# MoE combine: expert outputs scatter-added straight into the output tensor in DRAM, with ordering of the scatters taken from a slot table

A Trainium2 kernel in raw Bass, reviewed for correctness before it was run.

## The reference

~~~python
import numpy as np
import jax
import jax.numpy as jnp
def _softmax(x, axis=-1):
    return jax.nn.softmax(x, axis=axis)
def _gelu(x):
    return jax.nn.gelu(x, approximate=True)
def _silu(x):
    return jax.nn.silu(x)
def _sigmoid(x):
    return jax.nn.sigmoid(x)
def _layernorm(x, axis=-1, eps=1e-05):
    m = jnp.mean(x, axis=axis, keepdims=True)
    v = jnp.var(x, axis=axis, keepdims=True)
    return (x - m) / jnp.sqrt(v + eps)
def _scatter_add(tgt, idx, src, axis=0):
    return tgt.at[idx].add(src)
def _segment_sum(src, seg, n):
    return jax.ops.segment_sum(src, seg, n)
kernel_name = 'mk_seq_preln_d1_jaxref_r8_fcc31f'
def setup_inputs(seed: int=0):
    np.random.seed(seed)
    _w = jnp.asarray
    def _L0_attn_setup():
        import jax, jax.numpy as jnp
        import numpy as np
        B, T, C = (64, 32, 128)
        N_HEAD, HEAD_SIZE, KV_RANK = (16, 64, 128)
        BLOCK_SIZE = 32
        key = jax.random.key(seed)
        ks = jax.random.split(key, 5)
        HD = N_HEAD * HEAD_SIZE
        def init(k, shape):
            fan_in = shape[0]
            bound = 1.0 / np.sqrt(fan_in)
            return jax.random.uniform(k, shape, jnp.float32, -bound, bound)
        return {'x': jax.random.normal(ks[0], (B, T, C), jnp.float32), 'w_kv_down': init(ks[1], (C, KV_RANK)), 'w_kv_up': init(ks[2], (KV_RANK, 2 * HD)), 'w_q': init(ks[3], (C, HD)), 'w_out': init(ks[4], (HD, C))}
    _L0_attn_in = _L0_attn_setup()
    def _L0_ffn_setup():
        import jax, jax.numpy as jnp
        import numpy as np
        D_MODEL = 128
        HIDDEN = 512
        NUM_EXPERTS = 8
        TOP_K = 2
        DEPTH = 12
        DEPTH_SCALE = 1.0 / np.sqrt(DEPTH)
        key = jax.random.key(seed)
        k_x, k_r, k_g, k_u, k_d = jax.random.split(key, 5)
        s_in = 1.0 / np.sqrt(D_MODEL)
        s_hid = 1.0 / np.sqrt(HIDDEN)
        return {'x': jax.random.normal(k_x, (2, 256, D_MODEL), dtype=jnp.float32), 'Wr': jax.random.normal(k_r, (D_MODEL, NUM_EXPERTS), dtype=jnp.float32) * s_in, 'Wg': jax.random.normal(k_g, (NUM_EXPERTS, D_MODEL, HIDDEN), dtype=jnp.float32) * s_in, 'Wu': jax.random.normal(k_u, (NUM_EXPERTS, D_MODEL, HIDDEN), dtype=jnp.float32) * s_in, 'Wd': jax.random.normal(k_d, (NUM_EXPERTS, HIDDEN, D_MODEL), dtype=jnp.float32) * s_hid}
    _L0_ffn_in = _L0_ffn_setup()
    _d = {'L0_attn_x': _L0_attn_in['x'], 'L0_attn_w_kv_down': _L0_attn_in['w_kv_down'], 'L0_attn_w_kv_up': _L0_attn_in['w_kv_up'], 'L0_attn_w_q': _L0_attn_in['w_q'], 'L0_attn_w_out': _L0_attn_in['w_out'], 'L0_ffn_Wr': _L0_ffn_in['Wr'], 'L0_ffn_Wg': _L0_ffn_in['Wg'], 'L0_ffn_Wu': _L0_ffn_in['Wu'], 'L0_ffn_Wd': _L0_ffn_in['Wd']}
    _x0 = _d['L0_attn_x']
    _d['L0_attn_x'] = jax.random.normal(jax.random.fold_in(jax.random.key(seed), 1), (8, 512, 128), dtype=_x0.dtype)
    del _x0
    return _d
def reference(L0_attn_x, L0_attn_w_kv_down, L0_attn_w_kv_up, L0_attn_w_q, L0_attn_w_out, L0_ffn_Wr, L0_ffn_Wg, L0_ffn_Wu, L0_ffn_Wd):
    def _L0_attn_ref(x, w_kv_down, w_kv_up, w_q, w_out):
        import jax, jax.numpy as jnp
        import numpy as np
        B, T, C = (64, 32, 128)
        N_HEAD, HEAD_SIZE, KV_RANK = (16, 64, 128)
        BLOCK_SIZE = 32
        Bx, Tx, Cx = x.shape
        HD = N_HEAD * HEAD_SIZE
        latent_kv = x @ w_kv_down
        kv = latent_kv @ w_kv_up
        k, v = (kv[..., :HD], kv[..., HD:])
        k = k.reshape(Bx, Tx, N_HEAD, HEAD_SIZE)
        v = v.reshape(Bx, Tx, N_HEAD, HEAD_SIZE)
        q = (x @ w_q).reshape(Bx, Tx, N_HEAD, HEAD_SIZE)
        scale = HEAD_SIZE ** (-0.5)
        att = jnp.einsum('bqhd,bkhd->bhqk', q, k) * scale
        causal = jnp.tril(jnp.ones((Tx, Tx), dtype=bool))
        att = jnp.where(causal, att, -jnp.inf)
        att = jax.nn.softmax(att, axis=-1)
        y = jnp.einsum('bhqk,bkhd->bqhd', att, v)
        y = y.reshape(Bx, Tx, HD)
        return y @ w_out
    def _L0_ffn_ref(x, Wr, Wg, Wu, Wd):
        import jax, jax.numpy as jnp
        import numpy as np
        D_MODEL = 128
        HIDDEN = 512
        NUM_EXPERTS = 8
        TOP_K = 2
        DEPTH = 12
        DEPTH_SCALE = 1.0 / np.sqrt(DEPTH)
        B, T, C = x.shape
        flat_x = x.reshape(-1, C)
        logits = flat_x @ Wr
        top_vals, top_idx = jax.lax.top_k(logits, TOP_K)
        rw = jax.nn.softmax(top_vals.astype(jnp.float32), axis=-1).astype(x.dtype)
        combine = jnp.sum(rw[..., None] * jax.nn.one_hot(top_idx, NUM_EXPERTS, dtype=x.dtype), axis=1)
        g = jnp.einsum('nc,ech->neh', flat_x, Wg)
        u = jnp.einsum('nc,ech->neh', flat_x, Wu)
        h = jax.nn.silu(g) * u
        eo = jnp.einsum('neh,ehc->nec', h, Wd) * DEPTH_SCALE
        out = jnp.einsum('ne,nec->nc', combine, eo)
        return out.reshape(B, T, C)
    x = L0_attn_x
    x = x + _L0_attn_ref(_layernorm(x, axis=-1), L0_attn_w_kv_down, L0_attn_w_kv_up, L0_attn_w_q, L0_attn_w_out)
    x = x + _L0_ffn_ref(_layernorm(x, axis=-1), L0_ffn_Wr, L0_ffn_Wg, L0_ffn_Wu, L0_ffn_Wd)
    return x
_drawn_inputs = setup_inputs
def setup_inputs(seed=0):
    import zlib
    import numpy as np
    out = dict(_drawn_inputs(seed))
    spreads = {}
    factors = {'L0_attn_w_q': 6.597}
    for name, (base, spread) in spreads.items():
        noise = np.random.default_rng([zlib.crc32(name.encode()), seed]).standard_normal(out[name].shape)
        drawn = base * np.exp(spread * noise) if base else spread * noise
        out[name] = jnp.asarray(drawn.astype(out[name].dtype))
    for name, factor in factors.items():
        out[name] = (out[name] * factor).astype(out[name].dtype)
    return out
~~~

## The kernel before

This version passed the check below.

Parts that the change does not touch are left out, as marked.

~~~python
from contextlib import ExitStack
import numpy as np
import concourse.bass as bass
from concourse import mybir
F32 = mybir.dt.float32
F32R = mybir.dt.float32r
BF16 = mybir.dt.bfloat16
I32 = mybir.dt.int32
U32 = mybir.dt.uint32
ALU = mybir.AluOpType
ACT = mybir.ActivationFunctionType
AX = mybir.AxisListType
P = 128
B, T, C = 8, 512, 128
NT = T // P
NH, HD = 16, 64
NP = NH // 2
R = 128
NTOK = B * T
TILES = NTOK // P
RING = 4
E, HID, K = 8, 512, 2
HC = HID // P
STEPS = B * NP
REGION = NTOK
XB = 4
FILLS = NP
ORDER = [1, 0, 2, 3]
POS = {i: k for k, i in enumerate(ORDER)}
ROW = C + 2
SLOTS = (NTOK * K + E * (P - 1)) // P
TURNS, LEFT = divmod(SLOTS, RING)
SCALE = HD ** -0.5
DEPTH_SCALE = 12 ** -0.5
EPS = 1e-5
MASKED = -1e30
BIG = 3e38
RANK_COL, TOTAL_COL = 64, 128
def seen(eng, sem, count):
    if not isinstance(count, int) or count > 0:
        eng.wait_ge(sem, count)
def before(m, q):
    return (m, q - 1) if q else (m - 1, RING - 1)
def after(m, q):
    return (m, q + 1) if q < RING - 1 else (m + 1, 0)
def layer(nc, x, w_down, w_up, w_q, w_out, Wr, Wg, Wu, Wd, out):
    ctx = ExitStack()
    with ctx:
        def sb(name, shape, dt=F32):
            return ctx.enter_context(nc.sbuf_tensor(name, shape, dt))
        def sem(name):
            return ctx.enter_context(nc.semaphore(name))
        rows_dram = nc.dram_tensor("routed_rows", [E * REGION, ROW], F32).ap()
        expert_dram = nc.dram_tensor("expert_out", [K * NTOK, C], F32).ap()
        X = sb("X", [P, TILES, C])
        XT = sb("XT", [P, 2, NTOK], F32R)
        Wb = sb("Wb", [P, E, 1024], F32R)
        Wo_sb = sb("Wo_sb", [P, NP, C])
        W_ffn = sb("W_ffn", [P, E, 2 * HID])
        W_dn = sb("W_dn", [P, E, HC, C])
        prob = sb("prob", [P, 2 * 1280])
        PT = sb("PT", [P, 2, NT, NT, P])
        qk_sb = sb("qk_sb", [P, 2, T])
# ... lines 64 to 86 left out
        ones_bf = sb("ones_bf", [P, P], BF16)
        const_i = sb("const_i", [P, P], I32)
        expert_id = sb("expert_id", [P, NT, E])
        slot_id = sb("slot_id", [P, SLOTS])
        dest = sb("dest", [P, K, NT])
        logit = sb("logit", [P, NT, E])
# ... lines 93 to 99 left out
        weight = sb("weight", [P, K, NT])
        base = sb("base", [P, E])
        pos = sb("pos", [P, NT, E])
        picked = sb("picked", [P, K, NT, E])
        row_f = sb("row_f", [P, K, NT])
        row_i = sb("row_i", [P, K, NT], I32)
        count = sb("count", [1, E])
        count_i = sb("count_i", [1, E], I32)
        tiles_of = sb("tiles_of", [1, E])
        ends = sb("ends", [1, E])
        jump = sb("jump", [1, E])
        past, jumps = (prob[0:1, o:o + SLOTS * (E - 1)].rearrange("p (j e) -> p j e", e=E - 1) for o in (0, T))
        table_f = sb("table_f", [1, 2, SLOTS])
        table = sb("table", [1, 2, SLOTS], I32)
        gate_v = sb("gate_v", [P, 1], I32)
        gate_p = sb("gate_p", [P, RING + 1])
        meta_w = sb("meta_w", [P, RING])
        meta_row = sb("meta_row", [P, RING], I32)
        up_hi = Wb[:, :, :]
        up_lo = XT[:, :, :].rearrange("p a n -> p (a n)").rearrange("p (e n) -> p e n", e=E)
        x_in_tile = [routed[:, 0, q, :] for q in range(RING)]
        xT_tile = [xT_sb[:, q, :, :] for q in range(2)]
        silu_sb = [prob[:, q * T:(q + 1) * T] for q in range(2)]
        h_sb = [prob[:, (2 + q) * T:(3 + q) * T] for q in range(2)]
        hT_sb = [outT, xn2T]
        eo_sb = [prob[:, 4 * T + q * C:4 * T + (q + 1) * C] for q in range(2)]
        back = W_ffn[:, :, :].rearrange("p e n -> p (e n)").rearrange("p (k t c) -> p k t c", k=K, c=C)
        w_up_sb = W_ffn[:, 0:2, :].rearrange("p a n -> p (a n)")
        w_q_sb = W_ffn[:, 2, :]
        w_down_sb = W_ffn[:, 4, 0:R]
        Wq, Wk, Wv = ([Wb[:, a, :] for a in blocks] for blocks in ((2, 3), (6, 7), (0, 4)))
        low_ps = ctx.enter_context(nc.psum_tensor("low_ps", [P, 2 * T], F32))
        mid_ps = ctx.enter_context(nc.psum_tensor("mid_ps", [P, 2 * T], F32))
        top_ps = ctx.enter_context(nc.psum_tensor("top_ps", [P, 2 * T], F32))
        out_ps = ctx.enter_context(nc.psum_tensor("out_ps", [P, T], F32))
        post_ps = ctx.enter_context(nc.psum_tensor("post_ps", [P, T], F32))
# ... lines 136 to 139 left out
        SCATTER_EARLY, SCATTER_LATE = {7: 0, 8: 2, 1: 4}, {7: 1, 8: 3, 1: 5, 2: 6, 3: 7}
        SPLIT_HI = [1, 5, 0, 4, 2, 6, 3, 7]
        SPLIT_AT = {2: 1, 3: 2, 5: 3, 6: 4, 7: 5, 8: 8}
        def scores_at(i, h):
            ps, o = [(mid_ps, 384), (low_ps, 0), (mid_ps, 0), (top_ps, 0)][i]
            return ps[:, h * T + o:h * T + o + P * (i + 1)]
        def p_pair(i):
            o = P * i * (i + 1)
            return prob[:, o:o + 2 * P * (i + 1)].rearrange("p (h k) -> p h k", h=2)
        def p_at(i, h):
            o = 128 * i * (i + 1) + h * 128 * (i + 1)
            return prob[:, o:o + 128 * (i + 1)]
        def pt_ps(i):
            w = P * (i + 1)
            if i == 1:
                return low_ps[:, 0:2 * w].rearrange("p (h j q) -> p h j q", h=2, q=P)
            ps, o = {0: (top_ps, 384), 2: (top_ps, 0), 3: (low_ps, 0)}[i]
            return ps[:, :].rearrange("p (h n) -> p h n", h=2)[:, :, o:o + w].rearrange("p h (j q) -> p h j q", q=P)
        def pt_sb(i):
            return PT[:, :, 0:i + 1, i, :]
        def chunk_of(n):
            return n // NP, (n % NP) // NT, n % NT
        x_in = [sem(f"x_in{k}") for k in range(B)]
        w_in = sem("w_in")
        wo_in = sem("wo_in")
        consts = sem("consts")
        S = {n: sem(n) for n in (
            "stats_a", "aggr_a", "rstd_a", "xn_done", "xT_ready", "xThi_done", "xTlo_done",
            "wdT_ready", "wdT_copied", "kv_ready", "whi_done", "wlo_done",
            "qk_ready", "qk_copied", "v_ready", "v_copied", "s_ready", "max_done", "exp_done", "inv_done", "norm_done",
            "t0_ready", "t1_ready", "t2_ready", "t3_ready", "t0_copied", "t1_copied", "t2_copied", "t3_copied",
            "y_ready", "y_copied", "out_ready",
            "outT_copied", "outT_ready", "x2_done", "stats2", "rstd2", "xn2_done", "xn2T_ready", "xn2T_copied", "rows_copied",
            "logits_ready", "routing", "chosen_done", "gap_done", "gap_exp_done", "ranks_ready", "rows_done", "rows_written", "dest_done", "base_set", "gated",
            "wr_in", "zero_tile", "ffn_up_in", "ffn_down_in", "table_done", "tabling", "split_hi", "split_lo",
            "x_tile_in0", "x_tile_in1", "x_tile_in2", "x_tile_in3", "x_tile_T", "x_hi", "x_lo", "meta_done", "g_ready", "u_ready", "silu_done", "h_done",
            "hT_ready", "hT_copied", "eo_ready", "eo_done", "eo_out0", "eo_out1", "eo_out2", "eo_out3", "added", "stored")}
        back_in = [sem(f"back_in{k}") for k in range(4)]
        block = ctx.enter_context(nc.Block())
        @block.sync
        def _(sp):
            def load_x(b):
                sp.dma_start(X[:, b * NT:(b + 1) * NT, :],
                             x[b * T:(b + 1) * T, :].rearrange("(t p) c -> p t c", p=P)).then_inc(x_in[b], 16)
            load_x(0)
            sp.dma_start(w_down_sb, w_down).then_inc(w_in, 16)
            sp.dma_start(w_up_sb, w_up).then_inc(w_in, 16)
            sp.dma_start(w_q_sb, w_q).then_inc(w_in, 16)
            load_x(1)
            sp.dma_start(Wo_sb[:, :, :], w_out.rearrange("(g d) c -> d g c", d=P)).then_inc(wo_in, 16)
            for b in range(2, B):
                load_x(b)
            sp.dma_start(Wr_sb[:, :], Wr).then_inc(S["wr_in"], 16)
            sp.wait_ge(S["wlo_done"], 3)
            for e in range(E):
                sp.dma_start(W_ffn[:, e, 0:HID], Wg[e, :, :]).then_inc(S["ffn_up_in"], 16)
                sp.dma_start(W_ffn[:, e, HID:2 * HID], Wu[e, :, :]).then_inc(S["ffn_up_in"], 16)
            sp.wait_ge(S["rows_written"], 16 * FILLS)
            for e in range(E):
                sp.dma_start(W_dn[:, e, :, :], Wd[e, :, :].rearrange("(h p) c -> p h c", p=P)).then_inc(S["ffn_down_in"], 16)
            sp.wait_ge(S["table_done"], 1)
            sp.wait_ge(S["rows_written"], 16 * (K * NT * B + FILLS))
            def load_tile(m, q):
                j = RING * m + q
                row = nc.sync.value_load(table[0:1, 1, bass.ds(j, 1)], min_val=0, max_val=E * REGION - P)
                src = rows_dram[bass.ds(nc.sync.snap(row), P), :]
                seen(sp, S["meta_done"], 2 * (j - RING + 1))
                sp.dma_start(x_in_tile[q], src).then_inc(S[f"x_tile_in{q}"], 16)
            for q in range(RING):
                load_tile(0, q)
            with sp.Fori(1, TURNS) as m:
                for q in range(RING):
                    load_tile(m, q)
            for q in range(LEFT):
                load_tile(TURNS, q)
            for q in range(RING):
                sp.wait_ge(S[f"eo_out{q}"], 16 * (TURNS + (q < LEFT)))
            n = TILES // 4
            for k in range(4):
                for a in range(K):
                    r = a * NTOK + k * n * P
                    sp.dma_start(back[:, a, k * n:(k + 1) * n, :],
                                 expert_dram[r:r + n * P, :].rearrange("(t p) c -> p t c", p=P)).then_inc(back_in[k], 16)
            for k in range(4):
                sp.wait_ge(S["added"], 2 * k + 2)
                sp.dma_start(out[k * n * P:(k + 1) * n * P, :].rearrange("(t p) c -> p t c", p=P),
                             X[:, k * n:(k + 1) * n, :]).then_inc(S["stored"], 16)
            sp.wait_ge(S["stored"], 64)
        @block.gpsimd
        def _(pool):
            nc.gpsimd.memset(ident[:, :], 0.0).then_inc(consts, 1)
            nc.gpsimd.memset(mask[:, :], 0.0).then_inc(consts, 1)
            nc.gpsimd.memset(power[:, :], -0.5).then_inc(consts, 1)
            nc.gpsimd.memset(eps[:, :], EPS)
            nc.gpsimd.memset(W_dn[:, :, :, :].rearrange("p e h c -> p (e h c)")[:, 0:8 * ROW], 0.0).then_inc(S["zero_tile"], 1)
            pool.wait_ge(consts, 2)
            nc.gpsimd.affine_select(out=ident[:, :], in_=ident[:, :], compare_op=ALU.not_equal, fill=1.0,
                                    base=0, pattern=[[-1, P]], channel_multiplier=1).then_inc(consts, 1)
            nc.gpsimd.affine_select(out=mask[:, T - P:T], in_=mask[:, T - P:T], compare_op=ALU.is_ge, fill=MASKED,
                                    base=0, pattern=[[-1, P]], channel_multiplier=1).then_inc(consts, 1)
            nc.gpsimd.memset(before_bf[:, :], 0.0).then_inc(consts, 1)
            nc.gpsimd.memset(ones_bf[:, :], 1.0).then_inc(consts, 1)
            pool.wait_ge(consts, 7)
            nc.gpsimd.affine_select(out=before_bf[:, :], in_=before_bf[:, :], compare_op=ALU.is_ge, fill=1.0,
                                    base=0, pattern=[[-1, P]], channel_multiplier=1).then_inc(consts, 1)
            nc.gpsimd.iota(const_i[:, 0:NT * E], pattern=[[0, NT], [1, E]], base=0, channel_multiplier=0).then_inc(consts, 1)
            pool.wait_ge(consts, 9)
            nc.gpsimd.tensor_copy(expert_id[:, :, :].rearrange("p t e -> p (t e)"), const_i[:, 0:NT * E]).then_inc(consts, 1)
            pool.wait_ge(consts, 10)
            nc.gpsimd.iota(const_i[:, 0:SLOTS], pattern=[[1, SLOTS]], base=0, channel_multiplier=0).then_inc(consts, 1)
            pool.wait_ge(consts, 11)
            nc.gpsimd.tensor_copy(slot_id[:, :], const_i[:, 0:SLOTS]).then_inc(consts, 1)
            pool.wait_ge(consts, 12)
            nc.gpsimd.iota(const_i[:, 0:K * NT], pattern=[[NTOK, K], [P, NT]], base=1 - T, channel_multiplier=1).then_inc(consts, 1)
            pool.wait_ge(consts, 13)
            nc.gpsimd.tensor_copy(dest[:, :, :].rearrange("p k t -> p (k t)"), const_i[:, 0:K * NT]).then_inc(consts, 1)
            pool.wait_ge(consts, 5)
            def pre_rstd(b):
                seen(pool, S["aggr_a"], NT * b + NT)
                nc.gpsimd.tensor_tensor(rstd_a[:, :], mv_a[:, :, 1], eps[:, :], ALU.add).then_inc(S["rstd_a"], 1)
                seen(pool, S["rstd_a"], 2 * b + 1)
                nc.gpsimd.tensor_tensor(rstd_a[:, :], rstd_a[:, :], power[:, :], ALU.pow).then_inc(S["rstd_a"], 1)
            def norm(n, i):
                seen(pool, S["inv_done"], NT * n + POS[i] + 1)
                nc.gpsimd.tensor_tensor(p_pair(i), p_pair(i),
                                        row_inv[:, i, :].unsqueeze(2).to_broadcast([P, 2, P * (i + 1)]),
                                        ALU.mult).then_inc(S["norm_done"], 1)
            def post_rstd(b):
                seen(pool, S["stats2"], 8 * b + 8)
                nc.gpsimd.tensor_tensor(rstd[:, 0:NT], mv[:, 0:NT, 1], eps[:, :], ALU.add).then_inc(S["rstd2"], 1)
                seen(pool, S["rstd2"], 2 * b + 1)
                nc.gpsimd.tensor_tensor(rstd[:, 0:NT], rstd[:, 0:NT], power[:, 0:NT], ALU.pow).then_inc(S["rstd2"], 1)
            def post_scatter(b, first, end):
                if first == 0:
                    seen(pool, S["rows_done"], b + 1)
                    nc.gpsimd.tensor_tensor(gate_p[:, RING:RING + 1], eps[:, 0:1], eps[:, 0:1], ALU.add)
                for k, t in [(k, t) for k in range(K) for t in range(NT)][first:end]:
                    nc.gpsimd.indirect_dma_start(
                        out=rows_dram, out_offset=bass.IndirectOffsetOnAxis(ap=row_i[:, k, t:t + 1], axis=0),
                        in_=routed[:, k, t, :], in_offset=None).then_inc(S["rows_written"], 16)
            def scatter_at(post, k, part):
                b = post if k > 6 else post - 1
                if b >= 0:
                    post_scatter(b, part, part + 1)
            def fill(k):
                n = E * REGION // P // 8 // FILLS
                nc.gpsimd.dma_start(
                    rows_dram.rearrange("(k p a r) c -> k p a (r c)", k=FILLS, p=P, a=n)[k, :, :, :],
                    W_dn[:, :, :, :].rearrange("p e h c -> p (e h c)")[:, 0:8 * ROW].unsqueeze(1).to_broadcast([P, n, 8 * ROW])
                    ).then_inc(S["rows_written"], 16)
            def step(n, k, pre=None, post=None, fills=False):
                if n:
                    norm(n - 1, 3)
                if pre is not None and k == 2:
                    pre_rstd(pre)
                if post is not None and k == 3:
                    post_rstd(post)
                if post is not None and k in SCATTER_EARLY:
                    scatter_at(post, k, SCATTER_EARLY[k])
                norm(n, 1)
                if fills and k < FILLS:
                    fill(k)
                norm(n, 0)
                if post is not None and k in SCATTER_LATE:
                    scatter_at(post, k, SCATTER_LATE[k])
                norm(n, 2)
            pre_rstd(0)
            pool.wait_ge(S["zero_tile"], 1)
            for k in range(NP + 1):
                step(k, k, pre=1, fills=True)
            pool.wait_ge(S["rows_written"], 16 * FILLS)
            for m in range(1, B - 1):
                for k in range(1, NP + 1):
                    step(NP * m + k, k, pre=m + 1, post=m - 1)
            for k in range(1, NP):
                step(NP * (B - 1) + k, k, post=B - 2)
            norm(STEPS - 1, 3)
            post_scatter(B - 2, 2, 8)
            post_rstd(B - 1)
            post_scatter(B - 1, 0, 8)
            def scatter_tile(m, q):
                j = RING * m + q
                seen(pool, S["eo_done"], j + 1)
                nc.gpsimd.tensor_tensor(gate_p[:, q:q + 1], eps[:, 0:1], eps[:, 0:1], ALU.add)\
                    .then_inc(S["gated"], 1)
                nc.gpsimd.indirect_dma_start(
                    out=expert_dram, out_offset=bass.IndirectOffsetOnAxis(ap=meta_row[:, q:q + 1], axis=0),
                    in_=eo_sb[q % 2], in_offset=None, bounds_check=K * NTOK - 1, oob_is_err=False).then_inc(S[f"eo_out{q}"], 16)
            for q in range(RING):
                scatter_tile(0, q)
            with pool.Fori(1, TURNS) as m:
                for q in range(RING):
                    scatter_tile(m, q)
            for q in range(LEFT):
                scatter_tile(TURNS, q)
        @block.scalar
        def _(act):
# ... lines 337 to 358 left out
            def v_copy(n, half, t, bank=0):
                seen(act, S["v_ready"], n + 1)
                nc.scalar.activation(v_sb[:, half, t, :], mid_ps[:, bank * T:(bank + 1) * T], ACT.Copy).then_inc(S["v_copied"], 1)
            def step(n, k, cur=True, prev=True, nxt=True, pre=None, post=None, v=True):
                if post is not None and k == 1:
                    post_out(post)
# ... lines 365 to 383 left out
            def split_weights(k):
                act.wait_ge(S["ffn_up_in"], 32 * E)
                for e in SPLIT_HI[SPLIT_AT.get(k - 1, SPLIT_AT.get(k - 2, 0)):SPLIT_AT[k]]:
                    if e in (0, 4):
                        act.wait_ge(S["v_ready"], B * NP)
                    if e in (2, 3, 6, 7):
                        act.wait_ge(S["qk_ready"], STEPS)
                    nc.scalar.activation(up_hi[:, e, :], W_ffn[:, e, :], ACT.Copy).then_inc(S["split_hi"], 1)
            def post_out(b):
                seen(act, S["out_ready"], NP * (b + 1))
# ... lines 394 to 435 left out
            def tile_hT(m, q):
                j = RING * m + q
                seen(act, S["hT_ready"], j + 1)
                seen(act, S["eo_ready"], j - 1)
                nc.scalar.activation(hT_sb[q % 2][:, :], out_ps[:, :], ACT.Copy).then_inc(S["hT_copied"], 1)
            def turn(m, q, first=False, last=False, drain=False):
                if not last and not drain:
                    tile_xT(*after(m, q))
# ... lines 444 to 457 left out
        def _(dve):
            dve.wait_ge(consts, 5)
            def pre_stats(b):
                dve.wait_ge(x_in[b], 16)
# ... lines 462 to 467 left out
            def pre_norm(b):
                seen(dve, S["rstd_a"], 2 * b + 2)
                for t in range(NT):
                    nc.vector.tensor_scalar(xn_sb[:, t, :], X[:, NT * b + t, :],
                                            mv_a[:, t, 0:1], rstd_a[:, t:t + 1], ALU.subtract, ALU.mult).then_inc(S["xn_done"], 1)
            def pre_lo(b):
                seen(dve, S["xThi_done"], b + 1)
# ... lines 475 to 499 left out
            def y_copy(n):
                seen(dve, S["y_ready"], n + 1)
                nc.vector.tensor_copy(y_sb[:, :], y_ps).then_inc(S["y_copied"], 1)
            def step(n, k, cur=True, prev=True, pre=None, post=None):
                if cur:
                    maxes(n, 1)
# ... lines 506 to 535 left out
            def split_weights(k):
                for e in SPLIT_HI[SPLIT_AT.get(k - 1, SPLIT_AT.get(k - 2, 0)):SPLIT_AT[k]]:
                    dve.wait_ge(S["split_hi"], SPLIT_HI.index(e) + 1)
                    nc.vector.tensor_tensor(up_lo[:, e, :], W_ffn[:, e, :], up_hi[:, e, :].bitcast(F32), ALU.subtract)\
                        .then_inc(S["split_lo"], 1)
            def post_x2(b):
                seen(dve, S["outT_ready"], b + 1)
                xs = X[:, 4 * b:4 * b + 4, :].rearrange("p a c -> p (a c)")
                nc.vector.tensor_tensor(xs, post_ps[:, :], xs, ALU.add).then_inc(S["x2_done"], 1)
                seen(dve, S["x2_done"], b + 1)
                nc.vector.tensor_scalar(dest[:, :, :], dest[:, :, :], float(T), None, ALU.add).then_inc(S["dest_done"], 1)
                for t in range(NT):
                    nc.vector.bn_stats(stats[:, t, :], X[:, 4 * b + t, :])\
                        .then_inc(S["stats2"], 1)
                seen(dve, S["stats2"], 8 * b + 4)
                for t in range(NT):
                    nc.vector.bn_aggr(mv[:, t, :], stats[:, t, :]).then_inc(S["stats2"], 1)
            def post_xn2(b):
                seen(dve, S["rstd2"], 2 * b + 2)
                seen(dve, S["rows_written"], 16 * (K * NT * b + FILLS))
                for t in range(NT):
                    nc.vector.tensor_scalar(routed[:, 0, t, 0:C], X[:, 4 * b + t, :],
                                            mv[:, t, 0:1], rstd[:, t:t + 1], ALU.subtract, ALU.mult).then_inc(S["xn2_done"], 1)
            ROUTING = 21
            def post_choose(b):
                def made(k):
                    seen(dve, S["routing"], ROUTING * b + k)
                def sig(ins):
                    ins.then_inc(S["routing"], 1)
                seen(dve, S["logits_ready"], b + 1)
                sig(nc.vector.tensor_copy(logit[:, :, :].rearrange("p t e -> p (t e)"), post_ps[:, 0:NT * E]))
                for t in range(NT):
                    sig(nc.vector.max(top[:, t, :], post_ps[:, t * E:(t + 1) * E]))
                made(5)
                nc.vector.tensor_tensor(gap[:, :], top[:, :, 1], top[:, :, 0], ALU.subtract).then_inc(S["gap_done"], 1)
# ... lines 571 to 581 left out
            def post_rows(b):
# ... lines 583 to 606 left out
                nc.vector.tensor_copy(routed[:, :, :, C + 1], dest[:, :, :]).then_inc(S["rows_done"], 1)
            nc.vector.tensor_scalar(base[:, :], expert_id[:, 0, :], float(REGION), None, ALU.mult).then_inc(S["base_set"], 1)
            dve.wait_ge(S["base_set"], 1)
            step(0, 0, prev=False)
# ... lines 611 to 625 left out
            tabled = [0]
            def tab(ins):
                tabled[0] += 1
                ins.then_inc(S["tabling"], 1)
                dve.wait_ge(S["tabling"], tabled[0])
            tab(nc.vector.scalar_tensor_tensor(count[:, :], expert_id[0:1, 0, :], float(-REGION), base[0:1, :], ALU.mult, ALU.add))
            tab(nc.vector.tensor_scalar(count_i[:, :], count[:, :], float(P - 1), None, ALU.add))
            tab(nc.vector.tensor_single_scalar(count_i[:, :], count_i[:, :], 7, op=ALU.arith_shift_right))
            tab(nc.vector.tensor_copy(tiles_of[:, :], count_i[:, :]))
            tab(nc.vector.tensor_copy(ends[:, :], tiles_of[:, :]))
            for e in range(1, E):
                tab(nc.vector.tensor_tensor(ends[:, e:e + 1], ends[:, e - 1:e], ends[:, e:e + 1], ALU.add))
            tab(nc.vector.tensor_scalar(jump[:, :], tiles_of[:, :], float(-P), float(REGION), ALU.mult, ALU.add))
            shape = [1, SLOTS, E - 1]
            tab(nc.vector.tensor_tensor(past[:, :, :], slot_id[0:1, :].unsqueeze(2).to_broadcast(shape),
                                        ends[:, 0:E - 1].unsqueeze(1).to_broadcast(shape), ALU.is_ge))
            tab(nc.vector.tensor_tensor(jumps[:, :, :], past[:, :, :], jump[:, 0:E - 1].unsqueeze(1).to_broadcast(shape), ALU.mult))
            tab(nc.vector.tensor_reduce(table_f[:, 0, :], past[:, :, :], AX.X, ALU.add))
            tab(nc.vector.tensor_reduce(table_f[:, 1, :], jumps[:, :, :], AX.X, ALU.add))
            tab(nc.vector.scalar_tensor_tensor(table_f[:, 1, :], slot_id[0:1, :], float(P), table_f[:, 1, :], ALU.mult, ALU.add))
            tab(nc.vector.tensor_scalar(table_f[:, 1, :], table_f[:, 1, :], float(E * REGION - P), None, ALU.min))
            nc.vector.tensor_copy(table[:, :, :], table_f[:, :, :]).then_inc(S["table_done"], 1)
            def tile_xT(m, q):
                j = RING * m + q
                seen(dve, S["x_hi"], j + 1)
                nc.vector.tensor_tensor(xT_tile[q % 2][:, 1, :], post_ps[:, 0:P], xT_tile[q % 2][:, 0, :].bitcast(F32), ALU.subtract)\
                    .then_inc(S["x_lo"], 1)
            def tile_meta(m, q):
                j = RING * m + q
                seen(dve, S[f"x_tile_in{q}"], 16 * (m + 1))
                seen(dve, S["gated"], j - RING + 1)
                seen(dve, S[f"eo_out{q}"], 16 * m)
                nc.vector.tensor_copy(meta_w[:, q:q + 1], x_in_tile[q][:, C:C + 1]).then_inc(S["meta_done"], 1)
                nc.vector.tensor_scalar(meta_row[:, q:q + 1], x_in_tile[q][:, C + 1:C + 2], -1.0, None, ALU.add)\
                    .then_inc(S["meta_done"], 1)
            def tile_h(m, q):
                j = RING * m + q
                seen(dve, S["silu_done"], j + 1)
                seen(dve, S["u_ready"], j + 1)
                seen(dve, S["hT_ready"], j - 1)
                nc.vector.tensor_tensor(h_sb[q % 2], u_ps[q % 2], silu_sb[q % 2], ALU.mult).then_inc(S["h_done"], 1)
            def tile_eo(m, q):
                j = RING * m + q
                seen(dve, S["eo_ready"], j + 1)
                seen(dve, S["meta_done"], 2 * (j + 1))
                seen(dve, S[f"eo_out{(q - 2) % RING}"], 16 * (m + 1) if q >= 2 else 16 * m)
                nc.vector.tensor_scalar(eo_sb[q % 2], eo_ps[q % 2], meta_w[:, q:q + 1], None, ALU.mult).then_inc(S["eo_done"], 1)
            def turn(m, q, first=False, last=False, drain=False):
                if not last and not drain:
                    tile_xT(*after(m, q))
                    tile_meta(*after(m, q))
                if not drain:
                    tile_h(m, q)
                if not first:
                    tile_eo(*before(m, q))
            tile_xT(0, 0)
            tile_meta(0, 0)
            for q in range(RING):
                turn(0, q, first=(q == 0))
            with dve.Fori(1, TURNS) as m:
                for q in range(RING):
                    turn(m, q)
            for q in range(LEFT):
                turn(TURNS, q, last=(q == LEFT - 1))
            turn(TURNS, LEFT, drain=True)
            n = TILES // 4
            for k in range(4):
                xs = X[:, k * n:(k + 1) * n, :]
                dve.wait_ge(back_in[k], 32)
                nc.vector.tensor_tensor(xs, back[:, 0, k * n:(k + 1) * n, :], xs, ALU.add).then_inc(S["added"], 1)
                dve.wait_ge(S["added"], 2 * k + 1)
                nc.vector.tensor_tensor(xs, back[:, 1, k * n:(k + 1) * n, :], xs, ALU.add).then_inc(S["added"], 1)
        @block.tensor
        def _(pe):
            pe.wait_ge(consts, 5)
            pe.wait_ge(w_in, 48)
            nc.tensor.transpose(post_ps[:, 0:P], w_down_sb, ident[:, :]).then_inc(S["wdT_ready"], 1)
            pe.wait_ge(S["wdT_copied"], 1)
            for ps, o in ((top_ps, 0), (mid_ps, NH * HD)):
                for a in range(2):
                    last = nc.tensor.matmul(ps[:, a * T:(a + 1) * T], wdT[:, :], w_up_sb[:, o + a * T:o + (a + 1) * T], start=True, stop=True)
                last.then_inc(S["kv_ready"], 1)
            def passes(dst, ws, vs, start, stop, **kw):
                nc.tensor.matmul(dst, ws[0], vs[0], start=start, stop=False, **kw)
                nc.tensor.matmul(dst, ws[1], vs[0], start=False, stop=False, **kw)
                return nc.tensor.matmul(dst, ws[0], vs[1], start=False, stop=stop, **kw)
            def pre_T(b, x2=0):
                seen(pe, S["xn_done"], NT * b + NT)
                seen(pe, S["x2_done"], x2)
                for t in range(NT):
                    last = nc.tensor.transpose(post_ps[:, t * P:(t + 1) * P], xn_sb[:, t, :], ident[:, :])
# ... lines 717 to 724 left out
            def v_chunk(n, b, half, t, bank=0):
                seen(pe, S["xTlo_done"], b + 1)
                passes(mid_ps[:, bank * T:(bank + 1) * T], [XT[:, a, b * T + t * P:b * T + (t + 1) * P] for a in range(2)],
                       [w[:, half * T:(half + 1) * T] for w in Wv], True, True).then_inc(S["v_ready"], 1)
            def scores(n, i):
                if i == 1:
# ... lines 731 to 742 left out
                last.then_inc(S["s_ready"], 1)
            def transposes(n, i, cur=True):
                seen(pe, S["norm_done"], NT * n + POS[i] + 1)
                if i == 3 and cur:
# ... lines 747 to 768 left out
            def project_out(n, pair):
                seen(pe, S["y_copied"], n + 1)
                nc.tensor.matmul(out_ps[:, :], Wo_sb[:, pair, :], y_sb[:, :], start=(pair == 0), stop=(pair == NP - 1),
                                 skip_group_check=True).then_inc(S["out_ready"], 1)
            def step(m, k, cur=True, prev=True, nxt=True, pre=None, post=None, v=True):
                n = NP * m + k
                if cur:
# ... lines 776 to 863 left out
            def tile_xT(m, q):
                j = RING * m + q
                seen(pe, S[f"x_tile_in{q}"], 16 * (m + 1))
                seen(pe, S["x_lo"], j)
                nc.tensor.transpose(post_ps[:, 0:P], x_in_tile[q][:, 0:C], ident[:, :]).then_inc(S["x_tile_T"], 1)
            def tile_up(j, q, e, half):
                dst, o = (g_ps[q % 2], 0) if half == 0 else (u_ps[q % 2], HID)
# ... lines 871 to 879 left out
            def tile_hT(m, q):
# ... lines 881 to 883 left out
                for k in range(HC):
                    last = nc.tensor.transpose(out_ps[:, k * P:(k + 1) * P], h_sb[q % 2][:, k * P:(k + 1) * P], ident[:, :])
                last.then_inc(S["hT_ready"], 1)
            def tile_down(m, q, e):
                j = RING * m + q
                seen(pe, S["hT_copied"], j + 1)
                seen(pe, S["eo_done"], j - 1)
                for k in range(HC):
                    last = nc.tensor.matmul(eo_ps[q % 2], hT_sb[q % 2][:, k * P:(k + 1) * P],
                                            W_dn[:, bass.ds(e, 1), k, :].rearrange("p a c -> p (a c)"),
                                            start=(k == 0), stop=(k == HC - 1))
                last.then_inc(S["eo_ready"], 1)
            expert_reg = [nc.tensor.alloc_register(f"expert{q}") for q in range(RING)]
            def load_expert(m, q):
                nc.tensor.reg_load(expert_reg[q], table[0:1, 0, bass.ds(RING * m + q, 1)])
            def expert(q):
                return nc.tensor.snap(expert_reg[q], min_val=0, max_val=E - 1)
            def turn(m, q, first=False, last=False, drain=False):
                if not last and not drain:
                    tile_xT(*after(m, q))
# ... lines 904 to 912 left out
                if not first:
                    tile_down(*before(m, q), expert((q - 1) % RING))
            pe.wait_ge(S["table_done"], 1)
            pe.wait_ge(S["split_lo"], E)
            pe.wait_ge(S["ffn_down_in"], 16 * E)
            load_expert(0, 0)
            tile_xT(0, 0)
            for q in range(RING):
                turn(0, q, first=(q == 0))
            with pe.Fori(1, TURNS) as m:
                for q in range(RING):
                    turn(m, q)
            for q in range(LEFT):
                turn(TURNS, q, last=(q == LEFT - 1))
            turn(TURNS, LEFT, drain=True)
_INS = {"L0_attn_x": (NTOK, C), "L0_attn_w_kv_down": None, "L0_attn_w_kv_up": None, "L0_attn_w_q": None,
        "L0_attn_w_out": None, "L0_ffn_Wr": None, "L0_ffn_Wg": None, "L0_ffn_Wu": None, "L0_ffn_Wd": None}
def kernel(**inputs):
    import concourse.bacc as bacc
    from concourse.bass_utils import run_bass_kernel_spmd
    nc = bacc.Bacc("TRN2", target_bir_lowering=False, num_devices=1)
    arrays, args = {}, []
    for name, shape in _INS.items():
        a = np.ascontiguousarray(inputs[name])
        a = a.reshape(shape) if shape else a
        arrays[f"in_{name}"] = a
        args.append(nc.dram_tensor(f"in_{name}", a.shape, mybir.dt.from_np(a.dtype), kind="ExternalInput").ap())
    args.append(nc.dram_tensor("out_0", (NTOK, C), F32, kind="ExternalOutput").ap())
    layer(nc, *args)
    r = run_bass_kernel_spmd(nc, [arrays], core_ids=[0])
    return r.results[0]["out_0"].reshape(B, T, C)
~~~

## The change

The old version scattered weighted expert rows to a scratch DRAM tensor, read both copies of each token back and added them to the residual. This version stores the residual into `out` as each batch finishes and lets the GpSimd indirect DMA accumulate expert rows onto it, which removes the read-back tail. Tiles of one expert hold distinct tokens and may overlap in flight. A third table row makes a tile wait for its predecessor when the expert changes, and padding rows go to 128 spare rows after the tokens.

~~~diff
--- before.py
+++ after.py
@@ -35,8 +35,9 @@
 EPS = 1e-5
 MASKED = -1e30
 BIG = 3e38
 RANK_COL, TOTAL_COL = 64, 128
+FAR = 2 * NTOK
 def seen(eng, sem, count):
     if not isinstance(count, int) or count > 0:
         eng.wait_ge(sem, count)
 def before(m, q):
@@ -49,10 +50,9 @@
         def sb(name, shape, dt=F32):
             return ctx.enter_context(nc.sbuf_tensor(name, shape, dt))
         def sem(name):
             return ctx.enter_context(nc.semaphore(name))
-        rows_dram = nc.dram_tensor("routed_rows", [E * REGION, ROW], F32).ap()
-        expert_dram = nc.dram_tensor("expert_out", [K * NTOK, C], F32).ap()
+        rows_dram = nc.dram_tensor("routed_rows", [E * REGION + P, ROW], F32).ap()
         X = sb("X", [P, TILES, C])
         XT = sb("XT", [P, 2, NTOK], F32R)
         Wb = sb("Wb", [P, E, 1024], F32R)
         Wo_sb = sb("Wo_sb", [P, NP, C])
@@ -108,10 +108,12 @@
         tiles_of = sb("tiles_of", [1, E])
         ends = sb("ends", [1, E])
         jump = sb("jump", [1, E])
         past, jumps = (prob[0:1, o:o + SLOTS * (E - 1)].rearrange("p (j e) -> p j e", e=E - 1) for o in (0, T))
-        table_f = sb("table_f", [1, 2, SLOTS])
-        table = sb("table", [1, 2, SLOTS], I32)
+        table_f = sb("table_f", [1, 3, SLOTS])
+        table = sb("table", [1, 3, SLOTS], I32)
+        landed = sb("landed", [1, RING * (TURNS + 2)])
+        pad_row = sb("pad_row", [P, 1])
         gate_v = sb("gate_v", [P, 1], I32)
         gate_p = sb("gate_p", [P, RING + 1])
         meta_w = sb("meta_w", [P, RING])
         meta_row = sb("meta_row", [P, RING], I32)
@@ -122,9 +124,8 @@
         silu_sb = [prob[:, q * T:(q + 1) * T] for q in range(2)]
         h_sb = [prob[:, (2 + q) * T:(3 + q) * T] for q in range(2)]
         hT_sb = [outT, xn2T]
         eo_sb = [prob[:, 4 * T + q * C:4 * T + (q + 1) * C] for q in range(2)]
-        back = W_ffn[:, :, :].rearrange("p e n -> p (e n)").rearrange("p (k t c) -> p k t c", k=K, c=C)
         w_up_sb = W_ffn[:, 0:2, :].rearrange("p a n -> p (a n)")
         w_q_sb = W_ffn[:, 2, :]
         w_down_sb = W_ffn[:, 4, 0:R]
         Wq, Wk, Wv = ([Wb[:, a, :] for a in blocks] for blocks in ((2, 3), (6, 7), (0, 4)))
@@ -172,10 +173,9 @@
             "outT_copied", "outT_ready", "x2_done", "stats2", "rstd2", "xn2_done", "xn2T_ready", "xn2T_copied", "rows_copied",
             "logits_ready", "routing", "chosen_done", "gap_done", "gap_exp_done", "ranks_ready", "rows_done", "rows_written", "dest_done", "base_set", "gated",
             "wr_in", "zero_tile", "ffn_up_in", "ffn_down_in", "table_done", "tabling", "split_hi", "split_lo",
             "x_tile_in0", "x_tile_in1", "x_tile_in2", "x_tile_in3", "x_tile_T", "x_hi", "x_lo", "meta_done", "g_ready", "u_ready", "silu_done", "h_done",
-            "hT_ready", "hT_copied", "eo_ready", "eo_done", "eo_out0", "eo_out1", "eo_out2", "eo_out3", "added", "stored")}
-        back_in = [sem(f"back_in{k}") for k in range(4)]
+            "hT_ready", "hT_copied", "eo_ready", "eo_done", "eo_out0", "eo_out1", "eo_out2", "eo_out3", "x_out")}
         block = ctx.enter_context(nc.Block())
         @block.sync
         def _(sp):
             def load_x(b):
@@ -193,16 +193,20 @@
             sp.wait_ge(S["wlo_done"], 3)
             for e in range(E):
                 sp.dma_start(W_ffn[:, e, 0:HID], Wg[e, :, :]).then_inc(S["ffn_up_in"], 16)
                 sp.dma_start(W_ffn[:, e, HID:2 * HID], Wu[e, :, :]).then_inc(S["ffn_up_in"], 16)
-            sp.wait_ge(S["rows_written"], 16 * FILLS)
+            sp.wait_ge(S["rows_written"], 16 * (FILLS + 1))
             for e in range(E):
                 sp.dma_start(W_dn[:, e, :, :], Wd[e, :, :].rearrange("(h p) c -> p h c", p=P)).then_inc(S["ffn_down_in"], 16)
+            for b in range(B):
+                sp.wait_ge(S["x2_done"], b + 1)
+                sp.dma_start(out[b * T:(b + 1) * T, :].rearrange("(t p) c -> p t c", p=P),
+                             X[:, b * NT:(b + 1) * NT, :]).then_inc(S["x_out"], 16)
             sp.wait_ge(S["table_done"], 1)
-            sp.wait_ge(S["rows_written"], 16 * (K * NT * B + FILLS))
+            sp.wait_ge(S["rows_written"], 16 * (K * NT * B + FILLS + 1))
             def load_tile(m, q):
                 j = RING * m + q
-                row = nc.sync.value_load(table[0:1, 1, bass.ds(j, 1)], min_val=0, max_val=E * REGION - P)
+                row = nc.sync.value_load(table[0:1, 1, bass.ds(j, 1)], min_val=0, max_val=E * REGION)
                 src = rows_dram[bass.ds(nc.sync.snap(row), P), :]
                 seen(sp, S["meta_done"], 2 * (j - RING + 1))
                 sp.dma_start(x_in_tile[q], src).then_inc(S[f"x_tile_in{q}"], 16)
             for q in range(RING):
@@ -213,19 +217,8 @@
             for q in range(LEFT):
                 load_tile(TURNS, q)
             for q in range(RING):
                 sp.wait_ge(S[f"eo_out{q}"], 16 * (TURNS + (q < LEFT)))
-            n = TILES // 4
-            for k in range(4):
-                for a in range(K):
-                    r = a * NTOK + k * n * P
-                    sp.dma_start(back[:, a, k * n:(k + 1) * n, :],
-                                 expert_dram[r:r + n * P, :].rearrange("(t p) c -> p t c", p=P)).then_inc(back_in[k], 16)
-            for k in range(4):
-                sp.wait_ge(S["added"], 2 * k + 2)
-                sp.dma_start(out[k * n * P:(k + 1) * n * P, :].rearrange("(t p) c -> p t c", p=P),
-                             X[:, k * n:(k + 1) * n, :]).then_inc(S["stored"], 16)
-            sp.wait_ge(S["stored"], 64)
         @block.gpsimd
         def _(pool):
             nc.gpsimd.memset(ident[:, :], 0.0).then_inc(consts, 1)
             nc.gpsimd.memset(mask[:, :], 0.0).then_inc(consts, 1)
@@ -249,11 +242,19 @@
             nc.gpsimd.iota(const_i[:, 0:SLOTS], pattern=[[1, SLOTS]], base=0, channel_multiplier=0).then_inc(consts, 1)
             pool.wait_ge(consts, 11)
             nc.gpsimd.tensor_copy(slot_id[:, :], const_i[:, 0:SLOTS]).then_inc(consts, 1)
             pool.wait_ge(consts, 12)
-            nc.gpsimd.iota(const_i[:, 0:K * NT], pattern=[[NTOK, K], [P, NT]], base=1 - T, channel_multiplier=1).then_inc(consts, 1)
+            nc.gpsimd.iota(const_i[:, 0:K * NT], pattern=[[0, K], [P, NT]], base=-FAR - T, channel_multiplier=1).then_inc(consts, 1)
             pool.wait_ge(consts, 13)
             nc.gpsimd.tensor_copy(dest[:, :, :].rearrange("p k t -> p (k t)"), const_i[:, 0:K * NT]).then_inc(consts, 1)
+            pool.wait_ge(consts, 14)
+            nc.gpsimd.iota(const_i[:, 0:E], pattern=[[0, E]], base=NTOK, channel_multiplier=1).then_inc(consts, 1)
+            pool.wait_ge(consts, 15)
+            nc.gpsimd.tensor_copy(pad_row[:, :], const_i[:, 0:1]).then_inc(consts, 1)
+            pool.wait_ge(consts, 16)
+            nc.gpsimd.iota(const_i[:, 0:RING * (TURNS + 2)], pattern=[[16, TURNS + 2], [0, RING]], base=-16, channel_multiplier=0).then_inc(consts, 1)
+            pool.wait_ge(consts, 17)
+            nc.gpsimd.tensor_copy(landed[:, :], const_i[0:1, 0:RING * (TURNS + 2)]).then_inc(consts, 1)
             pool.wait_ge(consts, 5)
             def pre_rstd(b):
                 seen(pool, S["aggr_a"], NT * b + NT)
                 nc.gpsimd.tensor_tensor(rstd_a[:, :], mv_a[:, :, 1], eps[:, :], ALU.add).then_inc(S["rstd_a"], 1)
@@ -280,12 +281,15 @@
             def scatter_at(post, k, part):
                 b = post if k > 6 else post - 1
                 if b >= 0:
                     post_scatter(b, part, part + 1)
+            def fill_last():
+                nc.gpsimd.dma_start(rows_dram[E * REGION:E * REGION + P, :],
+                                    W_dn[:, :, :, :].rearrange("p e h c -> p (e h c)")[:, 0:ROW]).then_inc(S["rows_written"], 16)
             def fill(k):
                 n = E * REGION // P // 8 // FILLS
                 nc.gpsimd.dma_start(
-                    rows_dram.rearrange("(k p a r) c -> k p a (r c)", k=FILLS, p=P, a=n)[k, :, :, :],
+                    rows_dram[0:E * REGION, :].rearrange("(k p a r) c -> k p a (r c)", k=FILLS, p=P, a=n)[k, :, :, :],
                     W_dn[:, :, :, :].rearrange("p e h c -> p (e h c)")[:, 0:8 * ROW].unsqueeze(1).to_broadcast([P, n, 8 * ROW])
                     ).then_inc(S["rows_written"], 16)
             def step(n, k, pre=None, post=None, fills=False):
                 if n:
@@ -306,9 +310,10 @@
             pre_rstd(0)
             pool.wait_ge(S["zero_tile"], 1)
             for k in range(NP + 1):
                 step(k, k, pre=1, fills=True)
-            pool.wait_ge(S["rows_written"], 16 * FILLS)
+            fill_last()
+            pool.wait_ge(S["rows_written"], 16 * (FILLS + 1))
             for m in range(1, B - 1):
                 for k in range(1, NP + 1):
                     step(NP * m + k, k, pre=m + 1, post=m - 1)
             for k in range(1, NP):
@@ -318,14 +323,22 @@
             post_rstd(B - 1)
             post_scatter(B - 1, 0, 8)
             def scatter_tile(m, q):
                 j = RING * m + q
+                last = S[f"eo_out{(q - 1) % RING}"]
+                if not isinstance(m, int):
+                    pool.wait_ge(last, nc.gpsimd.value_load(table[0:1, 2, bass.ds(j, 1)], min_val=1, max_val=16 * TURNS))
+                else:
+                    seen(pool, last, 16 * (m + 1 if q else m))
                 seen(pool, S["eo_done"], j + 1)
                 nc.gpsimd.tensor_tensor(gate_p[:, q:q + 1], eps[:, 0:1], eps[:, 0:1], ALU.add)\
                     .then_inc(S["gated"], 1)
                 nc.gpsimd.indirect_dma_start(
-                    out=expert_dram, out_offset=bass.IndirectOffsetOnAxis(ap=meta_row[:, q:q + 1], axis=0),
-                    in_=eo_sb[q % 2], in_offset=None, bounds_check=K * NTOK - 1, oob_is_err=False).then_inc(S[f"eo_out{q}"], 16)
+                    out=out, out_offset=bass.IndirectOffsetOnAxis(ap=meta_row[:, q:q + 1], axis=0),
+                    in_=eo_sb[q % 2], in_offset=None, bounds_check=NTOK + P - 1, oob_is_err=True,
+                    compute_op=ALU.add).then_inc(S[f"eo_out{q}"], 16)
+            pool.wait_ge(S["table_done"], 1)
+            pool.wait_ge(S["x_out"], 16 * B)
             for q in range(RING):
                 scatter_tile(0, q)
             with pool.Fori(1, TURNS) as m:
                 for q in range(RING):
@@ -551,9 +564,9 @@
                 for t in range(NT):
                     nc.vector.bn_aggr(mv[:, t, :], stats[:, t, :]).then_inc(S["stats2"], 1)
             def post_xn2(b):
                 seen(dve, S["rstd2"], 2 * b + 2)
-                seen(dve, S["rows_written"], 16 * (K * NT * b + FILLS))
+                seen(dve, S["rows_written"], 16 * (K * NT * b + FILLS + 1))
                 for t in range(NT):
                     nc.vector.tensor_scalar(routed[:, 0, t, 0:C], X[:, 4 * b + t, :],
                                             mv[:, t, 0:1], rstd[:, t:t + 1], ALU.subtract, ALU.mult).then_inc(S["xn2_done"], 1)
             ROUTING = 21
@@ -642,9 +655,13 @@
             tab(nc.vector.tensor_tensor(jumps[:, :, :], past[:, :, :], jump[:, 0:E - 1].unsqueeze(1).to_broadcast(shape), ALU.mult))
             tab(nc.vector.tensor_reduce(table_f[:, 0, :], past[:, :, :], AX.X, ALU.add))
             tab(nc.vector.tensor_reduce(table_f[:, 1, :], jumps[:, :, :], AX.X, ALU.add))
             tab(nc.vector.scalar_tensor_tensor(table_f[:, 1, :], slot_id[0:1, :], float(P), table_f[:, 1, :], ALU.mult, ALU.add))
-            tab(nc.vector.tensor_scalar(table_f[:, 1, :], table_f[:, 1, :], float(E * REGION - P), None, ALU.min))
+            tab(nc.vector.tensor_scalar(table_f[:, 1, :], table_f[:, 1, :], float(E * REGION), None, ALU.min))
+            tab(nc.vector.memset(table_f[:, 2, 0:1], 0.0))
+            tab(nc.vector.tensor_tensor(table_f[:, 2, 1:SLOTS], table_f[:, 0, 1:SLOTS], table_f[:, 0, 0:SLOTS - 1], ALU.not_equal))
+            tab(nc.vector.scalar_tensor_tensor(table_f[:, 2, :], table_f[:, 2, :], 16.0, landed[:, 3:SLOTS + 3], ALU.mult, ALU.add))
+            tab(nc.vector.tensor_scalar(table_f[:, 2, :], table_f[:, 2, :], 1.0, None, ALU.max))
             nc.vector.tensor_copy(table[:, :, :], table_f[:, :, :]).then_inc(S["table_done"], 1)
             def tile_xT(m, q):
                 j = RING * m + q
                 seen(dve, S["x_hi"], j + 1)
@@ -655,9 +672,9 @@
                 seen(dve, S[f"x_tile_in{q}"], 16 * (m + 1))
                 seen(dve, S["gated"], j - RING + 1)
                 seen(dve, S[f"eo_out{q}"], 16 * m)
                 nc.vector.tensor_copy(meta_w[:, q:q + 1], x_in_tile[q][:, C:C + 1]).then_inc(S["meta_done"], 1)
-                nc.vector.tensor_scalar(meta_row[:, q:q + 1], x_in_tile[q][:, C + 1:C + 2], -1.0, None, ALU.add)\
+                nc.vector.tensor_scalar(meta_row[:, q:q + 1], x_in_tile[q][:, C + 1:C + 2], float(FAR), pad_row[:, 0:1], ALU.add, ALU.min)\
                     .then_inc(S["meta_done"], 1)
             def tile_h(m, q):
                 j = RING * m + q
                 seen(dve, S["silu_done"], j + 1)
@@ -687,15 +704,8 @@
                     turn(m, q)
             for q in range(LEFT):
                 turn(TURNS, q, last=(q == LEFT - 1))
             turn(TURNS, LEFT, drain=True)
-            n = TILES // 4
-            for k in range(4):
-                xs = X[:, k * n:(k + 1) * n, :]
-                dve.wait_ge(back_in[k], 32)
-                nc.vector.tensor_tensor(xs, back[:, 0, k * n:(k + 1) * n, :], xs, ALU.add).then_inc(S["added"], 1)
-                dve.wait_ge(S["added"], 2 * k + 1)
-                nc.vector.tensor_tensor(xs, back[:, 1, k * n:(k + 1) * n, :], xs, ALU.add).then_inc(S["added"], 1)
         @block.tensor
         def _(pe):
             pe.wait_ge(consts, 5)
             pe.wait_ge(w_in, 48)
@@ -936,8 +946,8 @@
         a = np.ascontiguousarray(inputs[name])
         a = a.reshape(shape) if shape else a
         arrays[f"in_{name}"] = a
         args.append(nc.dram_tensor(f"in_{name}", a.shape, mybir.dt.from_np(a.dtype), kind="ExternalInput").ap())
-    args.append(nc.dram_tensor("out_0", (NTOK, C), F32, kind="ExternalOutput").ap())
+    args.append(nc.dram_tensor("out_0", (NTOK + P, C), F32, kind="ExternalOutput").ap())
     layer(nc, *args)
     r = run_bass_kernel_spmd(nc, [arrays], core_ids=[0])
-    return r.results[0]["out_0"].reshape(B, T, C)
+    return r.results[0]["out_0"][:NTOK].reshape(B, T, C)
~~~

## The check

The check is the build for the chip, then a run in the instruction-level simulator with its race detector on. The run must end, and the outputs must be finite and agree with the reference within bounds. The ways it can end:

A. it passes
B. a data race: two accesses to the same memory (SBUF, PSUM or DRAM) that nothing orders, a PSUM bank conflict among them
C. a semaphore race: a wait that different increments can meet, or an increment or clear that is not ordered with a wait and can change what the wait sees
D. deadlock or hang: instructions wait on each other for ever, whether the build finds the cycle, the simulator stops, or the run times out
E. NaN or inf turns up in an output or on the way
F. wrong values: finite, but they differ from the reference by more than the check allows
G. a read of memory that was never written or still holds another tile's data, or an access out of bounds
H. the build refuses the kernel: no space, an operand or instruction that the hardware rules do not allow, or a check of the builder such as low-precision accumulation
I. the chip stops the program with an error

## The review, before the run

Sizes: SLOTS = 9208 // 128 = 71, so TURNS = 17 and LEFT = 3. FAR = 8192.

**Order of accumulating scatters.** Two tiles of different experts may name the same token, so they must not be in flight together.
- `landed[j+3]` is 16(m-1) for q = 0 and 16m for q ≥ 1. An expert change adds 16, which is exactly the count of `eo_out{(q-1)%4}` once tile j-1 has landed.
- Tiles up to j-2 are also covered. `eo_done` ≥ j+1 means `tile_eo(j)` ran, and it waited on `eo_out{(q - 2) % RING}`. `tile_eo(j-1)` had waited for j-3, and so on back.
- Only j-1 can be in flight beside j, and then only within one expert, where tokens are distinct.
- Tiles 0–3 and 68–70 take the static branch and are fully serial.

**Wait values.** The loop covers m = 1..16, so the largest value is 272 = `16 * TURNS`. The floor of 1 applies only at j = 4 without an expert change. It is met by tile 3's completion, since pool issues tile 7 later. Older increments on each semaphore landed before the next DMA on it was issued.

**Residual store.** X is final at `x2_done` b+1, sync waits for that, and the late adds into X are gone. Pool waits `x_out` 128, the sum of all eight stores, before the first scatter. No cycle appears: sync needs only DVE progress there.

**rows_written.** There are eight fills plus `fill_last`, giving 144, and pool waits for 144 before any routed scatter. The waits in `post_xn2`, the W_dn load and the tile load all gained the +1. The fill reads the zero part of W_dn before Wd overwrites it.

**Indices.**
- `dest` starts at -8704 and gains 512 per batch, so a routed row carries token - 8192. Adding FAR restores the token exactly in fp32.
- A zero row gives min(8192, 4096+p) = 4096+p, at most 4223, which equals `bounds_check`. Indices are unique within one DMA.
- The table clamp at 32768 reads the added zero block, so no real tile is accumulated twice.

**Constants.** `consts` runs on from 14 to 18 with a wait before each reuse of `const_i`. `landed` needs 76 ≤ 128 columns and its slice ends at 74. Its last copy has no direct wait, but later pool semaphores that DVE waits on follow it in order, as with `dest` before.

**End of kernel.** Sync waits 288, 288, 288 and 272 on the four `eo_out` semaphores, matching 18, 18, 18 and 17 scatters.

**Space.** About 0.9 KB per partition more in SBUF. The hidden allocations prevent a full sum, but nothing visible suggests a limit is crossed.

**Least trusted: `out` rows 4096–4223.** Two doubts sit there.
1. No DMA initialises them, yet the accumulate reads them. If the simulator gives NaN, then NaN + 0 stays NaN there. The rows are private per partition, never read by an engine, and cut off by `[:NTOK]`. This fails only if the simulator objects to NaN or an unwritten read inside an accumulating DMA.
2. Empty slots at the tail carry expert 7, so the table sees no change. If only 67 tiles or fewer are used, tile 67 and its predecessor can both add zeros to the same spare rows with no order. About 64 + 4 tiles are expected, and slots 68–70 are serial. With 68 or more used tiles no unordered pair exists. With 67 it would be a real unordered overlap, harmless in value. Roughly a quarter of random routings give that.

**Numerics.** fp32 adds in a different order only. Padding rows have weight 0 and x = 0, so they add finite zeros.

Neither doubt touches the returned values, and the ordering of real tokens is sound.

A 0.49, B 0.14, C 0.04, D 0.01, E 0.17, F 0.02, G 0.06, H 0.06, I 0.01

Forecast: A.

## The result

The version failed with a semaphore race.

~~~text
SemaphoreRace: Pool (I-1205) waits for semaphore $190 eo_out3 >= 1, which can be met part-way through Pool (I-1180) (incremented it to 16): on hardware the wait may pass before all of it has landed.
~~~

## The repair

A later version passed the same check. Against the failing version:

~~~diff
--- before.py
+++ after.py
@@ -320,19 +320,19 @@
                 step(NP * (B - 1) + k, k, post=B - 2)
             norm(STEPS - 1, 3)
             post_scatter(B - 2, 2, 8)
             post_rstd(B - 1)
             post_scatter(B - 1, 0, 8)
             def scatter_tile(m, q):
                 j = RING * m + q
                 last = S[f"eo_out{(q - 1) % RING}"]
                 if not isinstance(m, int):
-                    pool.wait_ge(last, nc.gpsimd.value_load(table[0:1, 2, bass.ds(j, 1)], min_val=1, max_val=16 * TURNS))
+                    pool.wait_ge(last, nc.gpsimd.value_load(table[0:1, 2, bass.ds(j, 1)], min_val=16, max_val=16 * TURNS))
                 else:
                     seen(pool, last, 16 * (m + 1 if q else m))
                 seen(pool, S["eo_done"], j + 1)
                 nc.gpsimd.tensor_tensor(gate_p[:, q:q + 1], eps[:, 0:1], eps[:, 0:1], ALU.add)\
                     .then_inc(S["gated"], 1)
                 nc.gpsimd.indirect_dma_start(
                     out=out, out_offset=bass.IndirectOffsetOnAxis(ap=meta_row[:, q:q + 1], axis=0),
                     in_=eo_sb[q % 2], in_offset=None, bounds_check=NTOK + P - 1, oob_is_err=True,
                     compute_op=ALU.add).then_inc(S[f"eo_out{q}"], 16)
@@ -654,19 +654,19 @@
                                         ends[:, 0:E - 1].unsqueeze(1).to_broadcast(shape), ALU.is_ge))
             tab(nc.vector.tensor_tensor(jumps[:, :, :], past[:, :, :], jump[:, 0:E - 1].unsqueeze(1).to_broadcast(shape), ALU.mult))
             tab(nc.vector.tensor_reduce(table_f[:, 0, :], past[:, :, :], AX.X, ALU.add))
             tab(nc.vector.tensor_reduce(table_f[:, 1, :], jumps[:, :, :], AX.X, ALU.add))
             tab(nc.vector.scalar_tensor_tensor(table_f[:, 1, :], slot_id[0:1, :], float(P), table_f[:, 1, :], ALU.mult, ALU.add))
             tab(nc.vector.tensor_scalar(table_f[:, 1, :], table_f[:, 1, :], float(E * REGION), None, ALU.min))
             tab(nc.vector.memset(table_f[:, 2, 0:1], 0.0))
             tab(nc.vector.tensor_tensor(table_f[:, 2, 1:SLOTS], table_f[:, 0, 1:SLOTS], table_f[:, 0, 0:SLOTS - 1], ALU.not_equal))
             tab(nc.vector.scalar_tensor_tensor(table_f[:, 2, :], table_f[:, 2, :], 16.0, landed[:, 3:SLOTS + 3], ALU.mult, ALU.add))
-            tab(nc.vector.tensor_scalar(table_f[:, 2, :], table_f[:, 2, :], 1.0, None, ALU.max))
+            tab(nc.vector.tensor_scalar(table_f[:, 2, :], table_f[:, 2, :], 16.0, None, ALU.max))
             nc.vector.tensor_copy(table[:, :, :], table_f[:, :, :]).then_inc(S["table_done"], 1)
             def tile_xT(m, q):
                 j = RING * m + q
                 seen(dve, S["x_hi"], j + 1)
                 nc.vector.tensor_tensor(xT_tile[q % 2][:, 1, :], post_ps[:, 0:P], xT_tile[q % 2][:, 0, :].bitcast(F32), ALU.subtract)\
                     .then_inc(S["x_lo"], 1)
             def tile_meta(m, q):
                 j = RING * m + q
                 seen(dve, S[f"x_tile_in{q}"], 16 * (m + 1))
~~~

## Which parts matter

Each of these was run through the same check:

- only the part of the repair at lines 663 to 663 (from `tab(nc.vector.tensor_scalar(table_f[:, 2, :], table_f[:, 2, :], 1.0, N`) of the failing version: passed the check

## Why

The fault is a wait threshold that is not a whole number of DMA completions. Each scatter ends with `.then_inc(S[f"eo_out{q}"], 16)`, so the meaningful values of an `eo_out` semaphore are multiples of 16. The new third row of the table is floored at 1 by `tab(nc.vector.tensor_scalar(table_f[:, 2, :], table_f[:, 2, :], 1.0, None, ALU.max))`, and one slot that the Pool loop reads can take that floor.

The count goes as follows. The iota that fills `landed` has pattern `[[16, TURNS + 2], [0, RING]]` and base -16, so element i holds 16·(i // 4) − 16. The table adds `landed[:, 3:SLOTS + 3]`, so slot j = 4m + q gets 16(m − 1) when q is 0 and 16m otherwise. An expert change between slots j − 1 and j adds 16.

The Pool loop reads these values for m from 1 to 16. The smallest is at m = 1, q = 0, which is j = 4. It is 0 when slots 3 and 4 belong to one expert and 16 when they do not. Slots 5, 6 and 7 have at least 16, and so does slot 8. Hence, of the slots that the loop reads, only j = 4 without an expert change is raised from 0 to 1.

For q = 0 the semaphore is `eo_out{(q - 1) % RING}`, which is `eo_out3`. The wait is therefore `eo_out3 >= 1`, as the tool prints. The increment that takes `eo_out3` to 16 is its first, from `scatter_tile(0, 3)`. That is tile 3, the I-1180 of the message, and I-1205 is the wait of tile 4 in the loop's first trip.

Both are issued by Pool, tile 3 first, and nothing between them waits for tile 3 to land. The increment of 16 can arrive in parts, so the threshold of 1 can be crossed while tile 3's scatter is still writing. The checker reports a wait that can pass before all of the DMA has landed.

The line that repairs it changes the floor from 1.0 to 16.0. The wait at j = 4 then becomes `eo_out3 >= 16`, which is tile 3's full count. Every other slot the loop reads already had a multiple of 16 of at least 16, so none of them changes. The run with only this line passed, so it is sufficient.

The other edit, `min_val=1` to `min_val=16` in the `value_load`, restates the bound to match and is not needed. That edit alone was not run.

The new wait does more than quiet the tool, since it now means that tile 3 has landed. The price is that the scatters of tiles 3 and 4 no longer overlap. The old wait, though, had no data to protect. In the floored case the two slots hold rows of one expert, where a token appears once.

Tile 3 is then not its expert's last tile, so the spare rows are not shared either. Tile 2 is covered by the wait on `eo_out{(q - 2) % RING}` in `tile_eo`.

The evidence does not settle whether a floor of 0, or skipping the wait when the value is 0, would also pass; neither was run. Some of the routing lines are left out, so distinct tokens within an expert is read from the reference and the visible code.

## On a chip

The early pass itself can happen on a chip: the Trainium skill's page "DMA: Bandwidth & Descriptors" says that a SWDGE transfer's 16 engines each post their own +1, so a count of 1 tells nothing about which bytes have landed. By the code it would probably do no harm here, because the wait is floored only when tiles 3 and 4 share an expert and so add to different rows of `out`. No chip run is shown.

## The review in hindsight

The review found the exact slot and then closed it wrongly: "The floor of 1 applies only at j = 4 without an expert change. It is met by tile 3's completion, since pool issues tile 7 later." It asked which DMA can raise `eo_out3` above 0 and answered that correctly.

It assumed without checking that this DMA raises the count in one step at its end. The scatter's own line says `.then_inc(S[f"eo_out{q}"], 16)`, and a threshold of 1 against an increment of 16 can be met part-way. Dividing every wait value by 16 would have shown it, since 1 is the only value the loop reads that is not a multiple. C received 0.04.

The arithmetic for the other wait values was right, and so was the argument that only tile j − 1 can be in flight beside tile j. The two doubts about rows 4096–4223 of `out` did not surface: the repaired version keeps those lines and passed the check. That run does not settle the case of 67 used tiles for other inputs.

## What to carry to other kernels

When a wait count on a DMA semaphore is computed or clamped, list every value it can take and check that each is a whole multiple of the DMA's increment. A floor or minimum counts as such a value; `max(…, 1)` on a semaphore that rises by 16 is, where the floor applies, a wait on part of a transfer. Naming the DMA that can meet a wait is not enough: the threshold must also be that DMA's full count.
